# Reordered Strassen-style projection products: block 0 merged into one sequence, deferred vector adds moved, PSUM pools re-laid after the bank change

A Trainium2 kernel in Tile, reviewed for correctness before it was run.

## The reference

~~~python
import numpy as np
import jax
import jax.numpy as jnp
def _softmax(x, axis=-1):
    return jax.nn.softmax(x, axis=axis)
def _gelu(x):
    return jax.nn.gelu(x, approximate=True)
def _silu(x):
    return jax.nn.silu(x)
def _sigmoid(x):
    return jax.nn.sigmoid(x)
def _layernorm(x, axis=-1, eps=1e-05):
    m = jnp.mean(x, axis=axis, keepdims=True)
    v = jnp.var(x, axis=axis, keepdims=True)
    return (x - m) / jnp.sqrt(v + eps)
def _scatter_add(tgt, idx, src, axis=0):
    return tgt.at[idx].add(src)
def _segment_sum(src, seg, n):
    return jax.ops.segment_sum(src, seg, n)
kernel_name = 'mk_prb_d1_jaxref_r4_309c20'
def setup_inputs(seed: int=0):
    np.random.seed(seed)
    _w = jnp.asarray
    def _L0_attn_setup():
        import jax, jax.numpy as jnp
        import numpy as np
        B, T, C = (8, 256, 512)
        def wkv(time_decay, time_first, k, v):
            w = -jnp.exp(time_decay)
            u = time_first
            b, t, c = k.shape
            k_t = jnp.transpose(k, (1, 0, 2))
            v_t = jnp.transpose(v, (1, 0, 2))
            def step(carry, kv):
                p, q, o = carry
                kt, vt = kv
                no = jnp.maximum(o, u + kt)
                A = jnp.exp(o - no)
                Bc = jnp.exp(u + kt - no)
                y = (A * p + Bc * vt) / (A * q + Bc)
                no2 = jnp.maximum(w + o, kt)
                A2 = jnp.exp(w + o - no2)
                B2 = jnp.exp(kt - no2)
                return ((A2 * p + B2 * vt, A2 * q + B2, no2), y)
            init = (jnp.zeros((b, c), k.dtype), jnp.zeros((b, c), k.dtype), jnp.full((b, c), -1e+38, k.dtype))
            _, y = jax.lax.scan(step, init, (k_t, v_t))
            return jnp.transpose(y, (1, 0, 2))
        key = jax.random.key(seed)
        k1, k2, k3, k4, k5 = jax.random.split(key, 5)
        x = jax.random.normal(k1, (B, T, C), dtype=jnp.float32)
        W_rvk = jax.random.normal(k2, (3 * C, C), dtype=jnp.float32) / np.sqrt(C).astype(np.float32)
        W_out = jax.random.normal(k3, (C, C), dtype=jnp.float32) / np.sqrt(C).astype(np.float32)
        time_decay = jax.random.normal(k4, (C,), dtype=jnp.float32) * 0.1
        time_first = jax.random.normal(k5, (C,), dtype=jnp.float32) * 0.1
        return {'x': x, 'W_rvk': W_rvk, 'W_out': W_out, 'time_decay': time_decay, 'time_first': time_first}
    _L0_attn_in = _L0_attn_setup()
    def _L0_ffn_setup():
        import jax, jax.numpy as jnp
        import numpy as np
        B, S, H = (2, 512, 512)
        INTER = 256
        N_ROUTED = 8
        ZERO = 4
        TOTAL = N_ROUTED + ZERO
        TOP_K = 2
        SCALE = 1.5
        key = jax.random.key(seed)
        k0, k1, k2, k3, k4, k5 = jax.random.split(key, 6)
        w = 0.02
        return {'hidden_states': jax.random.normal(k0, (B, S, H), jnp.float32), 'classifier_w': jax.random.normal(k1, (TOTAL, H), jnp.float32) * w, 'e_score_correction_bias': jax.random.normal(k2, (TOTAL,), jnp.float32) * w, 'gate_w': jax.random.normal(k3, (N_ROUTED, INTER, H), jnp.float32) * w, 'up_w': jax.random.normal(k4, (N_ROUTED, INTER, H), jnp.float32) * w, 'down_w': jax.random.normal(k5, (N_ROUTED, H, INTER), jnp.float32) * w}
    _L0_ffn_in = _L0_ffn_setup()
    _d = {'L0_attn_x': _L0_attn_in['x'], 'L0_attn_W_rvk': _L0_attn_in['W_rvk'], 'L0_attn_W_out': _L0_attn_in['W_out'], 'L0_attn_time_decay': _L0_attn_in['time_decay'], 'L0_attn_time_first': _L0_attn_in['time_first'], 'L0_ffn_classifier_w': _L0_ffn_in['classifier_w'], 'L0_ffn_e_score_correction_bias': _L0_ffn_in['e_score_correction_bias'], 'L0_ffn_gate_w': _L0_ffn_in['gate_w'], 'L0_ffn_up_w': _L0_ffn_in['up_w'], 'L0_ffn_down_w': _L0_ffn_in['down_w']}
    _x0 = _d['L0_attn_x']
    _d['L0_attn_x'] = jax.random.normal(jax.random.fold_in(jax.random.key(seed), 1), (1, 2048, 512), dtype=_x0.dtype)
    del _x0
    return _d
def reference(L0_attn_x, L0_attn_W_rvk, L0_attn_W_out, L0_attn_time_decay, L0_attn_time_first, L0_ffn_classifier_w, L0_ffn_e_score_correction_bias, L0_ffn_gate_w, L0_ffn_up_w, L0_ffn_down_w):
    def _L0_attn_ref(x, W_rvk, W_out, time_decay, time_first):
        import jax, jax.numpy as jnp
        import numpy as np
        B, T, C = (8, 256, 512)
        def wkv(time_decay, time_first, k, v):
            w = -jnp.exp(time_decay)
            u = time_first
            b, t, c = k.shape
            k_t = jnp.transpose(k, (1, 0, 2))
            v_t = jnp.transpose(v, (1, 0, 2))
            def step(carry, kv):
                p, q, o = carry
                kt, vt = kv
                no = jnp.maximum(o, u + kt)
                A = jnp.exp(o - no)
                Bc = jnp.exp(u + kt - no)
                y = (A * p + Bc * vt) / (A * q + Bc)
                no2 = jnp.maximum(w + o, kt)
                A2 = jnp.exp(w + o - no2)
                B2 = jnp.exp(kt - no2)
                return ((A2 * p + B2 * vt, A2 * q + B2, no2), y)
            init = (jnp.zeros((b, c), k.dtype), jnp.zeros((b, c), k.dtype), jnp.full((b, c), -1e+38, k.dtype))
            _, y = jax.lax.scan(step, init, (k_t, v_t))
            return jnp.transpose(y, (1, 0, 2))
        rvk = jnp.einsum('btc,dc->btd', x, W_rvk)
        r, v, k = jnp.split(rvk, 3, axis=-1)
        y = jax.nn.sigmoid(r) * wkv(time_decay, time_first, k, v)
        return jnp.einsum('btc,dc->btd', y, W_out)
    def _L0_ffn_ref(hidden_states, classifier_w, e_score_correction_bias, gate_w, up_w, down_w):
        import jax, jax.numpy as jnp
        import numpy as np
        B, S, H = (2, 512, 512)
        INTER = 256
        N_ROUTED = 8
        ZERO = 4
        TOTAL = N_ROUTED + ZERO
        TOP_K = 2
        SCALE = 1.5
        x = hidden_states
        total = classifier_w.shape[0]
        n_routed = gate_w.shape[0]
        logits = jnp.einsum('bsh,eh->bse', x, classifier_w)
        probs = jax.nn.softmax(logits, axis=-1)
        biased = probs + e_score_correction_bias
        _, idx = jax.lax.top_k(biased, TOP_K)
        rw = jnp.take_along_axis(probs, idx, axis=-1) * SCALE
        w_full = jnp.sum(jax.nn.one_hot(idx, total, dtype=x.dtype) * rw[..., None], axis=-2)
        g = jnp.einsum('bsh,eih->bsei', x, gate_w)
        u = jnp.einsum('bsh,eih->bsei', x, up_w)
        act = jax.nn.silu(g) * u
        expert_out = jnp.einsum('bsei,ehi->bseh', act, down_w)
        out = jnp.einsum('bse,bseh->bsh', w_full[..., :n_routed], expert_out)
        out = out + x * jnp.sum(w_full[..., n_routed:], axis=-1, keepdims=True)
        return out
    x = L0_attn_x
    xn = _layernorm(x, axis=-1)
    x = x + _L0_attn_ref(xn, L0_attn_W_rvk, L0_attn_W_out, L0_attn_time_decay, L0_attn_time_first) + _L0_ffn_ref(xn, L0_ffn_classifier_w, L0_ffn_e_score_correction_bias, L0_ffn_gate_w, L0_ffn_up_w, L0_ffn_down_w)
    return x
~~~

## The kernel before

This version passed the check below.

Parts that the change does not touch are left out, as marked.

~~~python
from contextlib import ExitStack
import numpy as np
import concourse.bass as bass
import concourse.tile as tile
from concourse import mybir
from concourse._compat import with_exitstack
from concourse.masks import make_identity, make_upper_triangular
F32 = mybir.dt.float32
BF16 = mybir.dt.bfloat16
I32 = mybir.dt.int32
U16 = mybir.dt.uint16
AF = mybir.ActivationFunctionType
ALU = mybir.AluOpType
AX = mybir.AxisListType
SP = mybir.EngineType.SP
P = 128
T = 2048
C = 512
CC = C // P
TB = 512
NTB = T // TB
NJ = TB // P
NT = T // P
E = 8
ET = 12
INTER = 256
IC = INTER // P
SCALE = 1.5
EPS = 1e-5
LOW = -3.0e38
O_INIT = -1.0e38
MIXED = 2
GROUP = 32
TILES = 23
MIXED_AT = (3, 7)
MAX_TILES = 40
FAR = 8192.0
NV = 5
HALF = TB // 2
QW = 32
@with_exitstack
def layer(ctx: ExitStack, tc: tile.TileContext, x, w_rvk, w_out, decay, first, cls, ebias, gu, down, out):
    nc = tc.nc
    def pool(name, bufs, **kw):
        return ctx.enter_context(tc.tile_pool(name=name, bufs=bufs, **kw))
    const = pool("const", 1)
    keep = pool("keep", 1)
    xyp = pool("xy", 5)
    ewp = pool("ew", 3)
    gathered = pool("gathered", 3)
    rows = pool("rows", 3)
    basep = pool("base", 3)
    small = pool("small", 2)
    kvp = pool("kv", 5)
    erp = pool("er", 6)
    sump = pool("sums", 1)
    five = pool("five", 2)
    dram = pool("dram", 1, space=bass.MemoryType.DRAM)
    psum = dict(space=bass.MemoryType.PSUM)
    ps_o = pool("ps_o", 2, **psum)
    early = ExitStack()
    ps_mm, ps_gu, ps_tr = (
        early.enter_context(tc.tile_pool(name=name, bufs=2, **psum)) for name in ("ps_mm", "ps_gu", "ps_tr")
    )
    banks = {}
    def change_banks():
        early.close()
        for name, n in (("gu", 1), ("p2", 1), ("p1", 2), ("p3", 1), ("pr", 1)):
            banks[name] = pool(f"ps_{name}", n, **psum)
    def bank(name, label, shape=(TB,)):
        return banks[name].tile([P, *shape], F32, tag=name, name=label)
    routing = ExitStack()
    rp = routing.enter_context(tc.tile_pool(name="route", bufs=1))
    xs = dram.tile([T, C], F32, tag="xs", name="xs")
    xt = {}
    def load_x(b):
        if b < 3:
            t = ewp.tile([P, NJ, C], F32, tag="gw", name=f"x{b}")
        else:
            t = xyp.tile([P, NJ, C], F32, tag="xy", name=f"x{b}")
        for j in range(NJ):
            i = b * NJ + j
            nc.sync.dma_start(t[:, j, :], x[i * P : (i + 1) * P, :])
            xt[i] = t[:, j, :]
    wrvk_sb = {}
    def load_w(n):
        wrvk_sb[n] = keep.tile([P, CC, C], F32, tag=f"wrvk{n}", name=f"wrvk{n}")
        nc.sync.dma_start(wrvk_sb[n], w_rvk[n])
    load_x(0)
    load_w(0)
    cls_sb = const.tile([P, CC, QW], F32, tag="cls", name="cls_sb")
    nc.sync.dma_start(cls_sb, cls)
    load_x(1)
    load_x(2)
    load_x(3)
    load_w(2)
    load_w(1)
    bias_sb = const.tile([P, ET], F32, tag="bias", name="bias_sb")
    nc.sync.dma_start(bias_sb, ebias.partition_broadcast(P))
    wdec = const.tile([P, CC], F32, tag="wdec", name="wdec")
    nc.sync.dma_start(wdec, decay)
    first_sb = const.tile([P, CC], F32, tag="first", name="first_sb")
    nc.sync.dma_start(first_sb, first)
    wout_sb = keep.tile([P, CC, C], F32, tag="wout", name="wout_sb")
# ... lines 105 to 109 left out
    ones = const.tile([P, P], BF16, tag="ones", name="ones")
    nc.vector.memset(ones, 1.0)
    blank = basep.tile([P, C], F32, tag="base", name="blank")
    nc.gpsimd.memset(blank, 0.0)
    def begin_output():
        nc.gpsimd.tensor_copy(spare[:, 1:2], mx[:, 0:1])
        for b in range(NTB):
            bs = slice(b * TB, (b + 1) * TB)
            nc.gpsimd.dma_start(out[bs, :], x[bs, :])
        nc.gpsimd.dma_start(out[T:, :], blank)
    ident = const.tile([P, P], F32, tag="ident", name="ident")
    make_identity(nc, ident)
    eps_sb = const.tile([P, 2], F32, tag="eps", name="eps_sb")
    nc.gpsimd.memset(eps_sb[:, 0:1], EPS)
    halves = const.tile([P, 2, ET], F32, tag="halves", name="halves")
    by_half = ident.rearrange("p (t c e) -> p t c e", t=2, c=2)
    nc.gpsimd.tensor_add(halves, by_half[:, :, 0, :ET], by_half[:, :, 1, :ET])
    before = const.tile([P, P], BF16, tag="before", name="before")
    make_upper_triangular(nc, before, 1.0, diag=False)
    rank = const.tile([P, ET], F32, tag="rank", name="rank")
    for n in range(ET):
        nc.gpsimd.memset(rank[:, n : n + 1], float(ET - n))
    def iota(shape, pattern, cm, tag, dt, base=0):
        i32 = rp.tile([P, *shape], I32, tag=f"{tag}_i", name=f"{tag}_i")
        nc.gpsimd.iota(i32, pattern=pattern, base=base, channel_multiplier=cm)
        t = const.tile([P, *shape], dt, tag=tag, name=tag)
        nc.gpsimd.tensor_copy(t, i32)
# ... lines 137 to 145 left out
    vals = rp.tile([P, 2, NT // 2, NV, 2], BF16, tag="vals", name="vals")
# ... lines 147 to 150 left out
    one8 = rp.tile([P, E], F32, tag="one8", name="one8")
    nc.gpsimd.memset(one8, 1.0)
    hotb = rp.tile([P, NT + 1, E], BF16, tag="hotb", name="hotb")
    nc.gpsimd.memset(hotb[:, NT, :], 0.0)
    state = []
    for c in range(CC):
        s = const.tile([P, 5], F32, tag=f"state{c}", name=f"state{c}")
# ... lines 158 to 161 left out
    mv = const.tile([P, NT, 2], F32, tag="mv", name="mv")
    rstd = const.tile([P, NT], F32, tag="rstd", name="rstd")
    shift = const.tile([P, NT], F32, tag="shift", name="shift")
    xnT = {}
    pl = ps_o.tile([P, NT, ET], F32, tag="o", name="pl")
    def norm(b, js=range(NJ)):
# ... lines 168 to 170 left out
        for j in js:
            i = b * NJ + j
            st = small.tile([P, 6], F32, tag="st", name=f"st{i}")
# ... lines 174 to 176 left out
        ve = small.tile([P, n], F32, tag="ve", name=f"ve{tag}")
        nc.vector.tensor_scalar_add(ve, var, EPS)
        sd = small.tile([P, n], F32, tag="sd", name=f"sd{tag}")
        nc.scalar.activation(sd, var, AF.Sqrt, bias=eps_sb[:, 0:1])
        r0 = small.tile([P, n], F32, tag="r0", name=f"r0{tag}")
        nc.vector.reciprocal(r0, sd)
        sq = small.tile([P, n], F32, tag="sq", name=f"sq{tag}")
# ... lines 184 to 197 left out
    def turn_block(b, js=range(NJ)):
        if js[0] == 0:
            xnT[b] = xyp.tile([P, CC, TB], F32, tag="xy", name=f"xnT{b}")
        cols = slice(js[0] * P, (js[-1] + 1) * P)
        for c in range(CC):
            if c % 2 == 0:
                pt = ps_tr.tile([P, TB], F32, tag="tr", name=f"pt{b}_{c}_{js[0]}")
            else:
                pt = ps_gu.tile([P, TB], F32, tag="gu", name=f"pt{b}_{c}_{js[0]}")
# ... lines 207 to 210 left out
    def half_r(c, h):
        if h == 0:
            first_r[c] = ps_mm.tile([P, TB], F32, tag="mm", name=f"pr0_{c}")
# ... lines 214 to 223 left out
        if h == 1:
            kvr[0, c, "r"] = erp.tile([P, TB], F32, tag="r", name=f"r0_{c}")
            nc.scalar.copy(kvr[0, c, "r"], first_r[c])
    lgs = {}
    def logits(b):
        lg = ps_tr.tile([P, HALF], F32, tag="tr", name=f"lg{b}")
# ... lines 230 to 240 left out
        lgs[b] = rows.tile([P, HALF], F32, tag="rb", name=f"lgs{b}")
# ... lines 242 to 249 left out
    def project_r(b, c):
        n = f"{b}_{c}"
        ps = ps_mm.tile([P, TB], F32, tag="mm", name=f"pr{n}")
        for k in range(CC):
# ... lines 254 to 260 left out
            if k < CC - 1:
                yield
        kvr[b, c, "r"] = erp.tile([P, TB], F32, tag="r", name=f"r{n}")
        nc.scalar.copy(kvr[b, c, "r"], ps)
        yield
    def scan(b, c):
        n = f"{b}_{c}"
# ... lines 268 to 270 left out
        if c == 0:
            yT[b] = xyp.tile([P, CC, TB], F32, tag="xy", name=f"yT{b}")
        obv = wk1.tile([P, 5, TB + 1], F32, tag="obv", name=f"obv{n}")
        nc.vector.tensor_copy(obv[:, :, 0:1], s.unsqueeze(2))
        o, bs, bvs = (obv[:, m, 0:TB] for m in range(3))
        o2, b2, bv, sq, sp = (obv[:, m, 1 : TB + 1] for m in range(5))
        nc.vector.tensor_tensor_scan(o2, w.to_broadcast([P, TB]), k, s[:, 0:1], ALU.add, ALU.max)
        a2 = wk1.tile([P, TB], F32, tag="a2", name=f"a2{n}")
        nc.vector.scalar_tensor_tensor(a2, o, w, k, ALU.add, ALU.subtract)
        yield
        nc.scalar.activation(b2, a2, AF.Relu)
        nc.scalar.activation(a2, a2, AF.Relu, scale=-1.0)
        nc.scalar.activation(b2, b2, AF.Exp, scale=-1.0)
        nc.scalar.activation(a2, a2, AF.Exp, scale=-1.0)
        yield
        v = kvr[b, c, "v"]
        nc.vector.tensor_mul(bv, b2, v)
# ... lines 288 to 294 left out
        nc.vector.scalar_tensor_tensor(num, bv, cf, sp, ALU.mult, ALU.add)
        yield
        if b + 1 < NTB:
            nc.scalar.copy(s.unsqueeze(2), obv[:, :, TB : TB + 1])
        def divide(h):
            hs = slice(h * HALF, (h + 1) * HALF)
# ... lines 301 to 303 left out
        for h in range(2):
            divisions.append(lambda h=h: divide(h))
            if (b, c) in units[-3:]:
                divide_some(len(divisions))
                yield
    divisions = []
    def divide_some(n):
        for _ in range(min(n, len(divisions))):
            divisions.pop(0)()
    wsum = {}
    left, owed = {}, []
    def weights(m, k):
        return wrvk_sb[m][:, 2 * k : 2 * k + 2, :]
    def sum_weights():
        for n in (2, 3, 4):
            wsum[n] = sump.tile([P, 2, C], F32, tag=f"T{n}", name=f"T{n}")
# ... lines 320 to 329 left out
    def sum_r_weights(first):
        def new(n):
            t = sump.tile([P, TB], F32, tag=f"R{n}", name=f"R{n}")
# ... lines 333 to 345 left out
    def sum_tokens(b, n):
        S = {}
        if b in left:
            S = left[b]
        left[b] = S
        S[n] = sump.tile([P, 2, HALF], F32, tag=f"S{n}", name=f"S{n}_{b}")
# ... lines 352 to 380 left out
    def sevens(b, c, with_r):
        n = f"{b}_{c}"
        t, ps = {}, {}
        def place(pool_, name, c_, role):
            t[role] = kvr[b, c_, name] = pool_.tile([P, TB], F32, tag=name, name=f"{name}{b}_{c_}")
            return t[role]
        def at(m):
            which = {2: "p2", 3: "p3", 5: "p3"}.get(m, "p1")
            if with_r and which != "p2":
                ps.setdefault("pr", None)
                if ps["pr"] is None:
                    ps["pr"] = bank("pr", f"pr{n}")
                h = which == "p3"
                return ps["pr"][:, h * HALF : (h + 1) * HALF]
            if m in (1, 2, 5) and not banks:
                pool_, tag = {"p1": (ps_mm, "mm"), "p2": (ps_gu, "gu"), "p3": (ps_tr, "tr")}[which]
                ps[which] = pool_.tile([P, TB], F32, tag=tag, name=f"{which}_{n}")
            elif m in (1, 2, 5):
                ps[which] = bank(which, f"{which}{'r' if with_r else ''}_{n}")
            return ps[which][:, :HALF]
        def multiply(m):
# ... lines 402 to 404 left out
                rows_ = lambda k: w[:, k, c // 2, :]
            else:
                a, w = factors(b, m)
                rows_ = lambda k: w[:, k, c * P : (c + 1) * P]
            first = m in (1, 2) or (m == 5 and not with_r)
            for k in range(2):
                nc.tensor.matmul(
                    dst,
                    rows_(k),
                    a[:, k, :],
                    start=(first and k == 0),
                    stop=(k == 1),
                    skip_group_check=True,
                )
            return dst
        def next_sums(*ns):
            if c == CC - 1 and 0 < b < NTB - 1:
                for m in ns:
                    owe(lambda m=m: sum_tokens(b + 1, m))
        pool_, k_at, v_at = (erp, ("r", c + 1), ("r", c)) if with_r else (kvp, ("k", c), ("v", c))
        def m1():
            src = multiply(1)
            nc.scalar.copy(place(pool_, *k_at, "k")[:, :HALF], src)
        def m6():
            src = multiply(6)
            nc.scalar.copy(place(pool_, *v_at, "v")[:, :HALF], src)
        def m5():
            src = multiply(5)
            if (b, c) in ((0, 2), (0, 3)):
                t["more"] = sump.tile([P, TB], F32, tag=f"R{2 * c - 2}", name=f"more{n}")
            else:
                t["more"] = five.tile([P, TB], F32, tag="more", name=f"more{'r' if with_r else ''}{n}")
            nc.scalar.copy(t["more"][:, HALF:], src)
        def m2():
            src = multiply(2)
            owe(lambda: nc.vector.tensor_add(t["k"][:, :HALF], t["k"][:, :HALF], src))
        def m7():
            src = multiply(7)
            nc.scalar.copy(t["v"][:, HALF:], src)
        def m4():
            src = multiply(4)
            nc.scalar.copy(t["k"][:, HALF:], src)
        def m3():
            src = multiply(3)
            nc.scalar.copy(t["more"][:, :HALF], src)
            owe(lambda: nc.vector.tensor_add(t["v"], t["v"], t["more"]))
        return {1: m1, 2: m2, 3: m3, 4: m4, 5: m5, 6: m6, 7: m7}, next_sums
    def first_pair(c, order):
        A, _ = sevens(0, c, False)
        B, _ = sevens(0, c + 1, False)
        for name in order.split():
            {"A": A, "B": B}[name[0]][int(name[1])]()
            yield
    def pair(b, c):
        A, _ = sevens(b, c, False)
        B, next_sums = sevens(b, c + 1, False)
        R, _ = sevens(b, c, True)
        order = "A1 A5 R1 A6 A2 R5 A7 A3 R6 A4 B1 R2 B5 B6 R7 B3 B7 R3 B2 B4 R4".split()
        done = set()
        for name in order:
            while owed and owed[0][0] <= clock[0]:
                owed.pop(0)[1]()
            {"A": A, "B": B, "R": R}[name[0]][int(name[1])]()
            done.add(name)
            for m, users in ((1, "B5 R5"), (2, "B6 R6"), (3, "B7 R7"), (4, "B3 R3")):
                if name in users and set(users.split()) <= done:
                    next_sums(m)
            clock[0] += 1
            yield
    clock = [0]
    def owe(work):
        owed.append((clock[0] + 2, work))
    def emit_owed(force=False):
        while owed and (force or not head):
            owed.pop(0)[1]()
    head = True
    units = [(b, c) for b in range(NTB) for c in range(CC)]
    def whole(gen):
        for _ in gen:
            pass
    def all_products():
        for c in (2, 3):
            yield from project_r(0, c)
        yield from first_pair(0, "A1 B1 A2 A6 B6 B2 A7 B7 A5 B5 A4 B4 A3 B3")
        yield from first_pair(2, "A1 B1 A5 A6 B6 B5 A7 B7 A3 A4 B4 B3 A2 B2")
        change_banks()
        for b in range(1, NTB):
            for c in range(0, CC, 2):
                yield from pair(b, c)
        emit_owed()
    products = all_products()
    def fill(n):
        for _ in range(n):
            next(products, None)
    def emit(n, at=0):
        for _ in range(n):
            owed.pop(at)[1]()
    manual = ExitStack()
    manual.enter_context(tc.manual_schedule())
    warm = ps_mm.tile([P, TB], F32, tag="mm", name="warm")
    for _ in range(20):
        nc.tensor.matmul(
            warm, ones, ones.unsqueeze(1).to_broadcast([P, TB // P, P]), start=True, stop=True
        )
    early_js, late_js = range(NJ // 2), range(NJ // 2, NJ)
    norm(0, early_js)
    turn_block(0, early_js)
    norm(0, late_js)
    half_r(0, 0)
    half_r(1, 0)
    turn_block(0, late_js)
    for b in range(NTB):
        if b + 1 < NTB:
            norm(b + 1)
        else:
            sum_weights()
            for n in range(1, 5):
                sum_tokens(0, n)
        if b == 0:
            half_r(0, 1)
        else:
            fill(1)
        logits(b)
        if b == 0:
            half_r(1, 1)
        fill(1)
        if b + 1 < NTB:
            turn_block(b + 1)
        add_halves(b)
    def wide(tag, n=1):
        shape = [P, NT, ET] if n == 1 else [P, n, NT, ET]
        return rp.tile(shape, F32, tag=tag, name=tag)
    def narrow(tag):
        return rp.tile([P, NT], F32, tag=tag, name=tag)
# ... lines 539 to 560 left out
        nc.vector.tensor_tensor(h, biased, per_expert(top), ALU.is_equal)
        nc.vector.tensor_tensor(h, h, per_tile(rank), ALU.mult)
        at = narrow("at")
        nc.vector.tensor_reduce(at, h, AX.X, ALU.max)
        nc.vector.tensor_tensor(h, h, per_expert(at), ALU.is_equal)
    best(0)
    nc.vector.scalar_tensor_tensor(biased, hot[:, 0], LOW, biased, ALU.mult, ALU.add)
    best(1)
    nc.vector.tensor_add(hotb[:, :NT, :], hot[:, 0, :, :E], hot[:, 1, :, :E])
    fill(9)
    pc = ps_o.tile([P, NT + 1, E], F32, tag="o", name="pc")
    nc.tensor.matmul(
        pc, ones, hotb[:, NT, :].unsqueeze(1).to_broadcast([P, NT + 1, E]), start=True, stop=False
    )
    for j in range(NT):
        nc.tensor.matmul(
            pc[:, j + 1 :, :],
            ones,
            hotb[:, j, :].unsqueeze(1).to_broadcast([P, NT - j, E]),
            start=False,
            stop=False,
        )
    nc.tensor.matmul(pc, before, hotb, start=False, stop=True)
    hot8 = rp.tile([P, 2, NT, E], F32, tag="hot8", name="hot8")
    nc.vector.tensor_copy(hot8, hot[:, :, :, :E])
    real = rp.tile([P, 2, NT], F32, tag="real", name="real")
    nc.vector.tensor_reduce(real, hot8, AX.X, ALU.add)
    far = rp.tile([P, 2, NT], F32, tag="far", name="far")
    nc.vector.tensor_scalar(far, real, -FAR, FAR, ALU.mult, ALU.add)
    nc.vector.tensor_tensor(hot, hot, probs.unsqueeze(1).to_broadcast([P, 2, NT, ET]), ALU.mult)
    wts = rp.tile([P, 2, NT], F32, tag="wts", name="wts")
    nc.vector.tensor_reduce(wts, hot[:, :, :, :E], AX.X, ALU.add)
    nc.vector.tensor_scalar_mul(wts, wts, 0.5 * SCALE)
    pairs = wts.rearrange("p m (j a) -> p m j a", a=2)
    for n in range(3):
        nc.vector.tensor_copy(vals[:, :, :, 2 + n, :], pairs)
        if n < 2:
            nc.vector.tensor_sub(pairs, pairs, vals[:, :, :, 2 + n, :])
    def narrow8(tag, dt=F32):
        return rp.tile([P, E], dt, tag=tag, name=tag)
    sum_first_weights()
    up_i = narrow8("up_i", I32)
    nc.vector.tensor_scalar(up_i, pc[:, NT, :], GROUP - 1.0, 0.0, ALU.add, ALU.max)
    split_i = const.tile([P, 2, E], I32, tag="split_i", name="split_i")
    nc.vector.tensor_single_scalar(split_i[:, 0, :], up_i, 2 * T - P, ALU.bitwise_and)
    nc.vector.tensor_single_scalar(split_i[:, 1, :], up_i, P - GROUP, ALU.bitwise_and)
    split = rp.tile([P, 2, E], F32, tag="split", name="split")
    nc.vector.tensor_copy(split, split_i)
    whole_places, rest_places = split[:, 0, :], split[:, 1, :]
    single = narrow8("single")
    nc.vector.tensor_single_scalar(single, rest_places, float(GROUP), ALU.is_equal)
    turns = const.tile([P, 2, E], F32, tag="turns", name="turns")
    taken = const.tile([P, 2, E], F32, tag="taken", name="taken")
    nc.vector.tensor_tensor_scan(turns[:, 1, :], one8, single, 0.0, ALU.mult, ALU.add)
    nc.vector.scalar_tensor_tensor(taken[:, 1, :], turns[:, 1, :], float(MIXED), single, ALU.is_le, ALU.mult)
    cand = narrow8("cand")
    nc.vector.scalar_tensor_tensor(cand, rest_places, 0.0, taken[:, 1, :], ALU.is_gt, ALU.subtract)
    nc.vector.tensor_tensor_scan(turns[:, 0, :], one8, cand, 0.0, ALU.mult, ALU.add)
    nc.vector.scalar_tensor_tensor(taken[:, 0, :], turns[:, 0, :], float(MIXED), cand, ALU.is_le, ALU.mult)
# ... lines 620 to 623 left out
    nc.vector.tensor_tensor_scan(ends, one8, need, float(MIXED * P), ALU.mult, ALU.add)
    base = narrow8("base")
    nc.vector.tensor_sub(base, ends, need)
    pos = rp.tile([P, NT, E], F32, tag="pos", name="pos")
    nc.vector.tensor_tensor(pos, pc[:, :NT, :], per_tile(base, E), ALU.add)
    there = rp.tile([P, 2, E], F32, tag="there", name="there")
    nc.vector.scalar_tensor_tensor(there[:, 0, :], turns[:, 0, :], -1.0, taken[:, 0, :], ALU.add, ALU.mult)
# ... lines 631 to 636 left out
    here = narrow8("here")
    nc.vector.tensor_add(here, whole_places, base)
    nc.vector.tensor_mul(here, here, mixed)
    nc.vector.scalar_tensor_tensor(here, there[:, 0, :], float(P), here, ALU.mult, ALU.subtract)
    moved = rp.tile([P, NT, E], F32, tag="moved", name="moved")
# ... lines 642 to 644 left out
    picked = rp.tile([P, 2, NT, E], F32, tag="picked", name="picked")
# ... lines 646 to 648 left out
    slot = rp.tile([P, 2, NT], F32, tag="slot", name="slot")
    nc.vector.tensor_reduce(slot, picked, AX.X, ALU.add)
    slot_i = const.tile([P, 2, NT], I32, tag="slot_i", name="slot_i")
    nc.vector.tensor_copy(slot_i, slot)
    low_i = rp.tile([P, 2, NT], I32, tag="low_i", name="low_i")
    nc.vector.tensor_single_scalar(low_i, slot_i, P - 1, ALU.bitwise_and)
    low = rp.tile([P, 2, NT], BF16, tag="low", name="low")
    nc.vector.tensor_copy(low, low_i)
    high_b = rp.tile([P, 2, NT], BF16, tag="high_b", name="high_b")
    nc.vector.tensor_sub(far, far, low)
    nc.vector.tensor_add(high_b, far, slot)
    def place_tiles():
        later = rp.tile([P, MAX_TILES, E - 1], F32, tag="later", name="later")
# ... lines 662 to 667 left out
        which = rp.tile([P, MAX_TILES + 1], F32, tag="which", name="which")
        nc.vector.tensor_reduce(which[:, :MAX_TILES], later, AX.X, ALU.add)
        nc.vector.tensor_scalar_mul(which[:, MAX_TILES:], ends[:, E - 1 :], 1.0 / P)
        which_i = const.tile([P, MAX_TILES + 1], I32, tag="which_i", name="which_i")
        nc.vector.tensor_copy(which_i, which)
        return which_i
    NK = 2 * NT
    pi = ps_o.tile([P, NV, MAX_TILES], F32, tag="o", name="pi")
    fill(16)
    H = NT // 2
    def in_pairs(a, m):
        return a[:, m].rearrange("p (j a) -> p j a", a=2)
    tok0 = ewp.tile([P, H, NV, MAX_TILES, 2], BF16, tag="gw", name="tok0")
    tok1 = ewp.tile([P, H, NV, MAX_TILES, 2], BF16, tag="gw", name="tok1")
    lowhot = ewp.tile([P, NK // 2, P, 2], BF16, tag="gw", name="lowhot")
    for m, tok in enumerate((tok0, tok1)):
# ... lines 684 to 686 left out
            lane.unsqueeze(1).to_broadcast([P, H, P, 2]),
            in_pairs(low, m).unsqueeze(2).to_broadcast([P, H, P, 2]),
            ALU.is_equal,
        )
        hh = rp.tile([P, H, MAX_TILES, 2], BF16, tag="hh", name=f"hh{m}")
        nc.vector.tensor_tensor(
            hh,
            tiles128.unsqueeze(1).to_broadcast([P, H, MAX_TILES, 2]),
            in_pairs(high_b, m).unsqueeze(2).to_broadcast([P, H, MAX_TILES, 2]),
            ALU.is_equal,
        )
        nc.vector.tensor_tensor(
            tok,
            hh.unsqueeze(2).to_broadcast([P, H, NV, MAX_TILES, 2]),
            vals[:, m].unsqueeze(3).to_broadcast([P, H, NV, MAX_TILES, 2]),
            ALU.mult,
        )
        for j in range(NT):
            k = m * NT + j
            nc.tensor.matmul(
                pi,
                lowhot[:, k // 2, :, k % 2],
                tok[:, j // 2, :, :, j % 2],
                start=(k == 0),
                stop=(k == NK - 1),
            )
        if m == 0:
            fill(2)
    which_i = place_tiles()
    emit(2)
    nc.vector.tensor_scalar_mul(wdec, wdec, -1.0)
    cfac = const.tile([P, CC], F32, tag="cfac", name="cfac")
    nc.vector.tensor_add(cfac, first_sb, wdec)
    nc.scalar.activation(cfac, cfac, AF.Exp)
    zero = rp.tile([P, 2, NT], F32, tag="zero", name="zero")
    nc.vector.tensor_reduce(zero, hot[:, :, :, E:], AX.X, ALU.add)
    zw = const.tile([P, NT], F32, tag="zw", name="zw")
    nc.vector.tensor_add(zw, zero[:, 0], zero[:, 1])
    nc.vector.tensor_scalar_mul(zw, zw, SCALE)
    pis = rp.tile([P, NV, MAX_TILES], F32, tag="pis", name="pis")
    nc.vector.tensor_copy(pis, pi)
    token = const.tile([P, MAX_TILES], F32, tag="token", name="token")
    nc.vector.scalar_tensor_tensor(token, pis[:, 0], float(P), pis[:, 1], ALU.mult, ALU.add)
    token_i = const.tile([P, MAX_TILES], I32, tag="token_i", name="token_i")
    nc.vector.tensor_scalar(token_i, token, -float(P), 0.0, ALU.add, ALU.max)
    empty = const.tile([P, MAX_TILES], F32, tag="empty", name="empty")
    nc.vector.tensor_scalar(empty, token, float(P), spare[:, 0:1], ALU.is_lt, ALU.mult)
    to_i = const.tile([P, MAX_TILES], I32, tag="to_i", name="to_i")
    nc.vector.scalar_tensor_tensor(to_i, token, -float(P), empty, ALU.add, ALU.add)
    wplace = const.tile([P, MAX_TILES], F32, tag="wplace", name="wplace")
    nc.vector.tensor_add(wplace, pis[:, 3], pis[:, 4])
    nc.vector.tensor_add(wplace, wplace, pis[:, 2])
    def mixed_tiles():
        nonlocal late_i, owner_i
        late = const.tile([P, 1 + MIXED], F32, tag="late", name="late")
        nc.vector.tensor_single_scalar(late[:, 0:1], tok_p, float(P - GROUP), ALU.is_ge)
        nc.vector.tensor_add(late[:, 1:], token[:, :MIXED], empty[:, :MIXED])
        nc.vector.tensor_scalar(late[:, 1:], late[:, 1:], spare[:, 0:1], late[:, 0:1], ALU.subtract, ALU.mult)
        late_i = const.tile([P, MIXED], I32, tag="late_i", name="late_i")
        nc.vector.tensor_scalar(late_i, late[:, 1:], spare[:, 0:1], -float(P), ALU.add, ALU.add)
        turn8 = const.tile([P, 2, E], F32, tag="turn8", name="turn8")
        nc.vector.tensor_mul(turn8, turns, taken)
        owns = const.tile([P, MIXED, 2, E], F32, tag="owns", name="owns")
# ... lines 750 to 758 left out
        owner = const.tile([P, MIXED, 2], F32, tag="owner", name="owner")
        nc.vector.tensor_reduce(owner, owns, AX.X, ALU.add)
        owner_i = const.tile([P, MIXED, 2], I32, tag="owner_i", name="owner_i")
# ... lines 762 to 764 left out
    seq = list(range(MIXED, TILES))
    for m, at in enumerate(MIXED_AT):
        seq.insert(at, m)
    def column(i):
        return seq[i] if i < TILES else 0
    def is_mixed(i):
        return i < TILES and seq[i] < MIXED
    parts = [(i, h) for i in range(TILES) for h in range(1 + is_mixed(i))]
    ahead = [sum(p[0] < i for p in parts) for i in range(TILES + 1)]
    def gather(i, token=token_i):
        xg = gathered.tile([P, C], F32, tag="xg", name=f"xg{i}")
# ... lines 776 to 782 left out
    def fetch(i, h=0, which=None):
# ... lines 784 to 793 left out
        w = ewp.tile([P, CC, 2 * INTER], F32, tag="gw", name=f"gw{i}_{h}")
        nc.sync.dma_start(w, gu[bass.ds(e, 1)].rearrange("o p c n -> p (o c) n"))
        s = st.setdefault(i, {"w": [], "e": [], "d": []})
        s["w"].append(w)
        s["e"].append(e)
    def fetch_down(i, h=0):
        d = ewp.tile([P, IC, C], F32, tag="dw", name=f"dw{i}_{h}")
# ... lines 801 to 803 left out
    def fetch_parts(what, i):
        while fetched[what] < min(ahead[i] + 3, len(parts)):
            (fetch if what == "w" else fetch_down)(*parts[fetched[what]])
            fetched[what] += 1
    def product(i, out_, lhs, rhs, c, last):
        if not is_mixed(i):
            nc.tensor.matmul(out_, lhs[:, c, :], rhs[0][:, c, :], start=(c == 0), stop=(c == last))
            return
# ... lines 812 to 821 left out
    def turn(i):
        pt = bank("gu", f"px{i}", (CC, P))
        for c in range(CC):
            nc.tensor.transpose(pt[:, c, :], st[i]["xg"][:, c * P : (c + 1) * P], ident)
        xgT = wk1.tile([P, CC, P], F32, tag="xgT", name=f"xgT{i}")
        nc.scalar.copy(xgT, pt)
        st[i]["xgT"] = xgT
    def flip(i):
        xp = wk1.tile([P, 2, C], U16, tag="xp", name=f"xp{i}")
        nc.scalar.copy(xp, st[i]["xg"].bitcast(U16).rearrange("p (c h) -> p h c", h=2))
        xq = ex_p.tile([P, 2 * CC, P], U16, tag="xq", name=f"xq{i}")
        nc.sync.dma_start_transpose(xq, xp.rearrange("p h c -> p (h c)"))
        st[i]["xq"] = xq
    def unite(i):
        xgT = wk1.tile([P, CC, P], F32, tag="xgT", name=f"xgT{i}")
# ... lines 837 to 841 left out
    def up(i, cs):
        if 0 in cs:
            st[i]["pg"] = bank("gu", f"pg{i}", (2, INTER))
        pg = st[i]["pg"]
        xgT, w = st[i]["xgT"], st[i]["w"]
# ... lines 847 to 859 left out
    def activate(i):
        pg = st[i]["pg"]
        act = ex_p.tile([P, INTER], F32, tag="act", name=f"act{i}")
# ... lines 863 to 865 left out
        st[i]["act"] = act
        if not is_mixed(i):
            st[i]["actT"] = act.rearrange("p (c t) -> p c t", c=IC)
    def turn_act(i):
        pt = ps_o.tile([P, IC, P], F32, tag="o", name=f"pa{i}")
        for c in range(IC):
            nc.tensor.transpose(pt[:, c, :], st[i]["act"][:, c * P : (c + 1) * P], ident)
        actT = wk1.tile([P, IC, P], F32, tag="actT", name=f"actT{i}")
        nc.scalar.copy(actT, pt)
        st[i]["actT"] = actT
    def finish(i, weight=wplace, to=to_i):
        po = ps_o.tile([P, C], F32, tag="o", name=f"po{i}")
        for c in range(IC):
            product(i, po, st[i]["actT"], st[i]["d"], c, IC - 1)
        yo = rows.tile([P, C], F32, tag="rb", name=f"yo{i}")
# ... lines 881 to 897 left out
    def scatter_held():
        while held:
            held.pop()()
    def first_half(i, n):
        fetch_parts("w", i)
        up(i, (0, 1))
        if i > 0 and is_mixed(i - 1):
            turn_act(i - 1)
        up(i, (2, 3))
# ... lines 907 to 920 left out
    def read_xn(b, js=range(NJ)):
        if b >= NTB - 2:
            t = ewp.tile([P, NJ, C], F32, tag="gw", name=f"xrows{b}")
        for j in js:
# ... lines 925 to 927 left out
            else:
                xrows[i] = basep.tile([P, C], F32, tag="base", name=f"xrow{i}")
            nc.sync.dma_start(xrows[i], xs[i * P : (i + 1) * P, :])
    def read_out(b):
        t = xyp.tile([P, NJ, C], F32, tag="xy", name=f"orows{b}")
# ... lines 933 to 943 left out
    def attention(b, js=range(NJ)):
        divide_some(len(divisions))
        for j in js:
            i = b * NJ + j
            if i >= (NTB - 2) * NJ - 2 and (j >= 2 if i in orows else j % 2 == 1):
                po = bank("p1", f"pw{i}")
            else:
                po = ps_o.tile([P, C], F32, tag="o", name=f"pw{i}")
            if i == NT - 1:
                for h, ph in enumerate((po, bank("p3", "pw_last"))):
                    hs = slice(h * C // 2, (h + 1) * C // 2)
                    for c in range(CC):
# ... lines 956 to 961 left out
                        )
                        yield
                    nc.vector.tensor_add(orows[i][:, hs], orows[i][:, hs], ph[:, : C // 2])
                    nc.sync.dma_start(out[i * P : (i + 1) * P, hs], orows[i][:, hs])
                continue
            for c in range(CC):
# ... lines 968 to 970 left out
                    wout_sb[:, c, :],
                    start=(c == 0),
                    stop=(c == CC - 1),
                )
                yield
            if i in orows:
                nc.vector.tensor_add(orows[i], orows[i], po)
                nc.sync.dma_start(out[i * P : (i + 1) * P, :], orows[i])
            else:
                nc.vector.scalar_tensor_tensor(
                    xrows[i], xrows[i], zw[:, i : i + 1], po, ALU.mult, ALU.add
                )
                added.append(i)
                if j % 2 == 1 and i < (NTB - 2) * NJ - 2:
                    accumulate()
    routing.close()
    wk1 = pool("wk1", 1)
    ex_p = pool("exp", 2)
    gather(0)
    gather(1)
    which_late = const.tile([P, 1], I32, tag="which_late", name="which_late")
    nc.gpsimd.tensor_copy(which_late[0:1, :], which_i[0:1, column(1) : column(1) + 1])
    gather(2)
    fetch(0)
    fetch(1, 0, which_late[0:1, 0:1])
    for i in range(2):
        fetch_down(i)
        fetched["w"] += 1
        fetched["d"] += 1
    fill(3)
    sum_tokens(1, 1)
    emit(1)
    sum_tokens(1, 2)
    emit(1)
    sum_r_weights(True)
    sum_tokens(1, 3)
    emit(2)
    sum_tokens(1, 4)
    sum_r_weights(False)
    emit(2)
    mixed_tiles()
    head = False
    fill(9)
    turn(0)
    flip(1)
    stages = [scan(*u) for u in units]
    DONE = 7 + 9 + 16 + 2 + 12
    STEPS = 2 * CC + 7 * CC + 21 * (len(units) - CC) // 2
    UNIT = 16.5
    after = {10: (0, 0), 12: (0, 1), 16: (0, 2), 18: (0, 3), 26: (1, 0), 28: (1, 1), 35: (1, 2), 36: (1, 3)}
    groups = -(-(STEPS - DONE) // CC) + len(after)
    total = groups * 3.43 + TILES * 5.2
    table = []
    def plan(at, what, *args):
        table.append((at, iter([(what, *args)]) if callable(what) else what))
    for at in (-1, 3, 5, 10, 11.5):
        plan(at, stages[0])
    for u in range(1, len(units)):
        for at in (0, 5, 7.5, 12, 14):
            plan((u - 1) * UNIT + 10.5 + at, stages[u])
    plan(3, gather, 3)
    one = total / groups / CC
    for m in range(groups):
        if m in after:
            b, j = after[m]
            group = attention(b, [j])
            plan(CC * m * one - 16, read_xn, b, [j])
            plan(CC * (m + 1) * one + 1, group)
        else:
            group = products
        for k in range(CC):
            plan((CC * m + k) * one, group)
    last = max(set(range(groups)) - set(after))
    plan(CC * (last + 1) * one + 1, products)
    spread = (total - 12) / TILES
    for i in range(TILES):
        plan(4 + spread * i, first_half, i, TILES)
        plan(4 + spread * (i + 0.6), second_half, i, TILES)
    plan(6 + spread * (TILES - 1), read_xn, NTB - 2)
    plan(7 + spread * TILES, read_xn, NTB - 1)
    plan(3 + spread * TILES, finish, TILES - 1)
    for _, work in sorted(table, key=lambda entry: entry[0]):
        todo = next(work, None)
        if todo:
            todo[0](*todo[1:])
    whole(attention(NTB - 2))
    manual.close()
    count = nc.values_load(
        which_i[0:1, MAX_TILES : MAX_TILES + 1],
        min_val=0,
        max_val=MAX_TILES,
        skip_runtime_bounds_check_because="a sum of E counts of at most 16, with 4096 places in all",
    )
    with tc.If(count > TILES):
        with tc.For_i(TILES, MAX_TILES, 1) as i:
# ... lines 1066 to 1068 left out
            ):
                cols[name] = small.tile([P, 1], dt, tag=f"col_{name}", name=f"col_{name}")
# ... lines 1071 to 1084 left out
):
    import concourse.bacc as bacc
    from concourse.bass_utils import run_bass_kernel_spmd
    def arr(a):
        return np.asarray(a)
# ... lines 1090 to 1093 left out
    laid = {
# ... lines 1095 to 1100 left out
        "ebias": arr(L0_ffn_e_score_correction_bias),
        "gu": np.concatenate([gate, up], axis=3),
        "down": arr(L0_ffn_down_w).reshape(E, C, IC, P).transpose(0, 3, 2, 1),
    }
    nc = bacc.Bacc("TRN2", target_bir_lowering=False, num_devices=1, dynamic_dma_scratch_size=4096)
    arrays, args = {}, []
    for name, a in laid.items():
        a = np.ascontiguousarray(a)
        arrays[f"in_{name}_dram"] = a
        args.append(
            nc.dram_tensor(f"in_{name}_dram", a.shape, mybir.dt.from_np(a.dtype), kind="ExternalInput").ap()
        )
    args.append(nc.dram_tensor("out_0_dram", (T + P, C), F32, kind="ExternalOutput").ap())
# ... lines 1114 to 1118 left out
~~~

## The change

The seven-product projections of the first token block are merged from two column pairs into one interleaved sequence of four. The tensor engine then waits less on PSUM evacuation and on deferred vector adds. The adds are issued earlier during routing, and the last two are held back into the planned phase, with their scratch tiles moved to the `base` pool. The first pair of block 1 gets an order that starts with products needing no precomputed sums, and the late PSUM pools are laid out so that its first product lands on banks that come free early.

~~~diff
--- before.py
+++ after.py
@@ -64,9 +64,9 @@
     )
     banks = {}
     def change_banks():
         early.close()
-        for name, n in (("gu", 1), ("p2", 1), ("p1", 2), ("p3", 1), ("pr", 1)):
+        for name, n in (("p1", 2), ("pr", 1), ("p2", 1), ("p3", 1), ("gu", 1)):
             banks[name] = pool(f"ps_{name}", n, **psum)
     def bank(name, label, shape=(TB,)):
         return banks[name].tile([P, *shape], F32, tag=name, name=label)
     routing = ExitStack()
@@ -430,9 +430,9 @@
             nc.scalar.copy(place(pool_, *v_at, "v")[:, :HALF], src)
         def m5():
             src = multiply(5)
             if (b, c) in ((0, 2), (0, 3)):
-                t["more"] = sump.tile([P, TB], F32, tag=f"R{2 * c - 2}", name=f"more{n}")
+                t["more"] = basep.tile([P, TB], F32, tag="base", name=f"more{n}")
             else:
                 t["more"] = five.tile([P, TB], F32, tag="more", name=f"more{'r' if with_r else ''}{n}")
             nc.scalar.copy(t["more"][:, HALF:], src)
         def m2():
@@ -448,22 +448,24 @@
             src = multiply(3)
             nc.scalar.copy(t["more"][:, :HALF], src)
             owe(lambda: nc.vector.tensor_add(t["v"], t["v"], t["more"]))
         return {1: m1, 2: m2, 3: m3, 4: m4, 5: m5, 6: m6, 7: m7}, next_sums
-    def first_pair(c, order):
-        A, _ = sevens(0, c, False)
-        B, _ = sevens(0, c + 1, False)
+    def first_four():
+        steps = {name: sevens(0, c, False)[0] for c, name in enumerate("ABCD")}
+        order = "A1 B1 A2 A6 B6 B2 A7 B7 A4 B4 C2 C1 D1 A5 D2 B5 C6 D6 A3 C7 B3 D7 C5 D5 C4 D4 C3 D3"
         for name in order.split():
-            {"A": A, "B": B}[name[0]][int(name[1])]()
+            steps[name[0]][int(name[1])]()
             yield
     def pair(b, c):
         A, _ = sevens(b, c, False)
         B, next_sums = sevens(b, c + 1, False)
         R, _ = sevens(b, c, True)
         order = "A1 A5 R1 A6 A2 R5 A7 A3 R6 A4 B1 R2 B5 B6 R7 B3 B7 R3 B2 B4 R4".split()
+        if (b, c) == (1, 0):
+            order = "A1 R1 A2 A5 A6 R2 A3 A7 R5 R6 A4 B1 R7 R3 B6 B5 R4 B7 B3 B2 B4".split()
         done = set()
         for name in order:
-            while owed and owed[0][0] <= clock[0]:
+            while not head and owed and owed[0][0] <= clock[0]:
                 owed.pop(0)[1]()
             {"A": A, "B": B, "R": R}[name[0]][int(name[1])]()
             done.add(name)
             for m, users in ((1, "B5 R5"), (2, "B6 R6"), (3, "B7 R7"), (4, "B3 R3")):
@@ -484,10 +486,9 @@
             pass
     def all_products():
         for c in (2, 3):
             yield from project_r(0, c)
-        yield from first_pair(0, "A1 B1 A2 A6 B6 B2 A7 B7 A5 B5 A4 B4 A3 B3")
-        yield from first_pair(2, "A1 B1 A5 A6 B6 B5 A7 B7 A3 A4 B4 B3 A2 B2")
+        yield from first_four()
         change_banks()
         for b in range(1, NTB):
             for c in range(0, CC, 2):
                 yield from pair(b, c)
@@ -586,8 +587,9 @@
     real = rp.tile([P, 2, NT], F32, tag="real", name="real")
     nc.vector.tensor_reduce(real, hot8, AX.X, ALU.add)
     far = rp.tile([P, 2, NT], F32, tag="far", name="far")
     nc.vector.tensor_scalar(far, real, -FAR, FAR, ALU.mult, ALU.add)
+    emit(2)
     nc.vector.tensor_tensor(hot, hot, probs.unsqueeze(1).to_broadcast([P, 2, NT, ET]), ALU.mult)
     wts = rp.tile([P, 2, NT], F32, tag="wts", name="wts")
     nc.vector.tensor_reduce(wts, hot[:, :, :, :E], AX.X, ALU.add)
     nc.vector.tensor_scalar_mul(wts, wts, 0.5 * SCALE)
@@ -712,9 +714,9 @@
             )
         if m == 0:
             fill(2)
     which_i = place_tiles()
-    emit(2)
+    emit(4)
     nc.vector.tensor_scalar_mul(wdec, wdec, -1.0)
     cfac = const.tile([P, CC], F32, tag="cfac", name="cfac")
     nc.vector.tensor_add(cfac, first_sb, wdec)
     nc.scalar.activation(cfac, cfac, AF.Exp)
@@ -996,22 +998,21 @@
     for i in range(2):
         fetch_down(i)
         fetched["w"] += 1
         fetched["d"] += 1
+    fill(2)
+    late = [owed.pop(0)[1] for _ in range(2)]
     fill(3)
     sum_tokens(1, 1)
-    emit(1)
     sum_tokens(1, 2)
     emit(1)
+    sum_tokens(1, 3)
+    sum_tokens(1, 4)
     sum_r_weights(True)
-    sum_tokens(1, 3)
-    emit(2)
-    sum_tokens(1, 4)
     sum_r_weights(False)
-    emit(2)
     mixed_tiles()
     head = False
-    fill(9)
+    fill(7)
     turn(0)
     flip(1)
     stages = [scan(*u) for u in units]
     DONE = 7 + 9 + 16 + 2 + 12
@@ -1028,8 +1029,10 @@
     for u in range(1, len(units)):
         for at in (0, 5, 7.5, 12, 14):
             plan((u - 1) * UNIT + 10.5 + at, stages[u])
     plan(3, gather, 3)
+    for work in late:
+        plan(9, work)
     one = total / groups / CC
     for m in range(groups):
         if m in after:
             b, j = after[m]
~~~

## The check

The check is the build for the chip, then a run in the instruction-level simulator with its race detector on. The run must end, and the outputs must be finite and agree with the reference within bounds. The ways it can end:

A. it passes
B. a data race: two accesses to the same memory (SBUF, PSUM or DRAM) that nothing orders, a PSUM bank conflict among them
C. a semaphore race: a wait that different increments can meet, or an increment or clear that is not ordered with a wait and can change what the wait sees
D. deadlock or hang: instructions wait on each other for ever, whether the build finds the cycle, the simulator stops, or the run times out
E. NaN or inf turns up in an output or on the way
F. wrong values: finite, but they differ from the reference by more than the check allows
G. a read of memory that was never written or still holds another tile's data, or an access out of bounds
H. the build refuses the kernel: no space, an operand or instruction that the hardware rules do not allow, or a check of the builder such as low-precision accumulation
I. the chip stops the program with an error

## The review, before the run

**Step counts.** `DONE` is still 7+9+16+2+12 = 46, because fill(2)+fill(3)+fill(7) = 12. That is 8 r steps, 28 steps of `first_four` and 10 of `pair(1, 0)`. The new orders hold 28 and 21 names, each product once per column.

**Deferred adds against `emit`.**
- fill(9) ends at B7 and owes A2, B2. The new `emit(2)` after `far` takes exactly those.
- fill(16) runs A4 to D5 and owes C2, D2, A3, B3. fill(2) runs C4, D4 and owes nothing, so `emit(4)` matches.
- The next fill(2) owes C3, D3, which become `late`. `owed` is then empty.
- fill(3) runs A1 R1 A2 of `pair(1, 0)`. `emit(1)` takes A2.
- No pop meets an empty list, and `late` holds the intended pair.

**Accumulation order.** p1 needs 1, 6, 7, 4 and p3 needs 5 before 3. A, B, C, D and the new A, B, R orders all keep this. R5 has `start=False` on the second half of `pr`. R1 comes first and, by the Trainium skill's "PSUM — Partial Sum Buffer", its start clears the whole bank's bits, so R5 overwrites and then accumulates. C2 before C1 is harmless: `t["k"]` is looked up only in the add, after C1.

**The tightest place: A3 before A7 in `pair(1, 0)`.** The add `t["v"] += t["more"]` needs A7's copy. A3 runs at clock 6 and is due at 8. At clock 7 only R2's add (due 7) is released, then A7 runs. A3's add is emitted at clock 8, after A7's copy. In the new orders the other columns have 7 before 3.

**Early PSUM slots (2 each).**
- mm: A4, B4 copy out before C1, D1.
- gu: the A2, B2 adds are emitted before C2, D2.
- tr: A3, B3 copy before C5, D5.

At `change_banks()` no remaining add reads an early bank, since the `late` adds read only SBUF. The new pools still total six banks beside `ps_o`.

**Late PSUM slots.** p2: A2's add comes before R2, and R2's at clock 7 before B2 at 19. p3: A3's copy at 6, B5 at 15. p1: two banks for A and B. pr: R1 to R4 ends at 16, and the next R1 is at 23.

**SBUF slots.**
- `five` (2): A3 and B3 of block 0 are added in `emit(4)` before pair A5 and R5. A's `more` is freed at clock 8, before B5 at 15. R's is freed at 15, before the next A5 at 22.
- `base` (3): `blank`, `more0_2`, `more0_3`. The first `xrow` load is planned at about 4·10·1.67−16 ≈ 50.6, while the `late` adds are at 9. `blank` needs only its output DMA. Shapes agree, as TB = C = 512.
- `kv`: B1 at about 1.67 follows the first scan stage at −1. B6 at about 6.7 follows the v read at 5.
- Block 1's S tiles reuse block 0's single slots. All readers of the latter, through D3, are already issued.

**Scan inputs.** v of (0,2) and (0,3) is complete at 9. scan(0,2) starts at 27. `plan(9, work)` wraps the lambda as a one-element tuple, which the loop calls correctly.

**Cross-engine cycles.** Vector's `emit(2)` waits on fill(9) products, none of which needs later vector work. `emit(4)` waits only on fill(16), whose inputs (T1, S, the gu slots) are produced earlier on vector. A5 of block 1 waits for S1, whose writer waits only for D5. No cycle was found.

**Least trust.** R1 now runs before `sum_r_weights`. It uses raw weights, but the selecting lines are not shown. If raw views were registered inside that function the build would fail. Products 1 and 2 need no sum, so this is unlikely. `late` is local in `mixed_tiles`, so the new name does not clash.

**Numerics** are unchanged: the same sums in the same association.

A 86%, B 2%, C 1%, D 4%, E 1%, F 2%, G 1%, H 3%, I 0%.

Forecast: A

## The result

The version passed the check.

## An earlier try

An earlier version of this change deadlocked:

~~~text
DeadlockException: Deadlock detected!
Tile xg3_1067 (needed by I-1070, InstDMACopy from kernel.py::778) is waiting for a slot of tag 'xg' of pool 'gathered' (bufs=3); all of that tag's slots are held by xg0_912, xg1_916, xg2_922.
Tile k1_1_977 (needed by I-978, InstTensorCopy from kernel.py::427) is waiting for a slot of tag 'k' of pool 'kv' (bufs=5); all of that tag's slots are held by k0_0_643, k0_1_648, k0_2_773, k0_3_778, k1_0_967.
If the tiles on a line above must be live at the same time, raise bufs= for their tag or give some of them another tag.
  line 1111, in kernel: with tile.TileContext(nc) as tc:
~~~

From that version to this one:

~~~diff
--- before.py
+++ after.py
@@ -455,19 +455,19 @@
         for name in order.split():
             steps[name[0]][int(name[1])]()
             yield
     def pair(b, c):
         A, _ = sevens(b, c, False)
         B, next_sums = sevens(b, c + 1, False)
         R, _ = sevens(b, c, True)
         order = "A1 A5 R1 A6 A2 R5 A7 A3 R6 A4 B1 R2 B5 B6 R7 B3 B7 R3 B2 B4 R4".split()
         if (b, c) == (1, 0):
-            order = "A1 R1 B1 A2 A5 A6 B6 A3 A7 B7 B5 A4 B2 R6 B4 R5 R7 B3 R2 R3 R4".split()
+            order = "A1 R1 A2 A5 A6 R2 A3 A7 R5 R6 A4 B1 R7 R3 B6 B5 R4 B7 B3 B2 B4".split()
         done = set()
         for name in order:
             while not head and owed and owed[0][0] <= clock[0]:
                 owed.pop(0)[1]()
             {"A": A, "B": B, "R": R}[name[0]][int(name[1])]()
             done.add(name)
             for m, users in ((1, "B5 R5"), (2, "B6 R6"), (3, "B7 R7"), (4, "B3 R3")):
                 if name in users and set(users.split()) <= done:
                     next_sums(m)
@@ -993,45 +993,51 @@
     which_late = const.tile([P, 1], I32, tag="which_late", name="which_late")
     nc.gpsimd.tensor_copy(which_late[0:1, :], which_i[0:1, column(1) : column(1) + 1])
     gather(2)
     fetch(0)
     fetch(1, 0, which_late[0:1, 0:1])
     for i in range(2):
         fetch_down(i)
         fetched["w"] += 1
         fetched["d"] += 1
-    fill(6)
-    for n in range(1, 5):
-        sum_tokens(1, n)
-    emit(2)
+    fill(2)
+    late = [owed.pop(0)[1] for _ in range(2)]
+    fill(3)
+    sum_tokens(1, 1)
+    sum_tokens(1, 2)
+    emit(1)
+    sum_tokens(1, 3)
+    sum_tokens(1, 4)
     sum_r_weights(True)
     sum_r_weights(False)
     mixed_tiles()
     head = False
-    fill(6)
+    fill(7)
     turn(0)
     flip(1)
     stages = [scan(*u) for u in units]
     DONE = 7 + 9 + 16 + 2 + 12
     STEPS = 2 * CC + 7 * CC + 21 * (len(units) - CC) // 2
     UNIT = 16.5
     after = {10: (0, 0), 12: (0, 1), 16: (0, 2), 18: (0, 3), 26: (1, 0), 28: (1, 1), 35: (1, 2), 36: (1, 3)}
     groups = -(-(STEPS - DONE) // CC) + len(after)
     total = groups * 3.43 + TILES * 5.2
     table = []
     def plan(at, what, *args):
         table.append((at, iter([(what, *args)]) if callable(what) else what))
     for at in (-1, 3, 5, 10, 11.5):
         plan(at, stages[0])
     for u in range(1, len(units)):
         for at in (0, 5, 7.5, 12, 14):
             plan((u - 1) * UNIT + 10.5 + at, stages[u])
     plan(3, gather, 3)
+    for work in late:
+        plan(9, work)
     one = total / groups / CC
     for m in range(groups):
         if m in after:
             b, j = after[m]
             group = attention(b, [j])
             plan(CC * m * one - 16, read_xn, b, [j])
             plan(CC * (m + 1) * one + 1, group)
         else:
             group = products
~~~

## Which parts matter

Each of these was run through the same check:

- the change without its part at lines 68 to 68 (from `for name, n in (("gu", 1), ("p2", 1), ("p1", 2), ("p3", 1), ("pr", 1))`) of the kernel before: passed the check

## Why

A place without slack is the `k` tag of `kvp = pool("kv", 5)`, and the earlier try shows what breaks it. `first_four` fills four of the five slots with `k0_0` to `k0_3`, and A1 of `pair(1, 0)` takes the fifth for `k1_0`. The next `k` tile is `k1_1`, written by the copy in B1. It needs `k0_0` to be released, and the shown readers of `k0_0` include the first stage of `scan(0, 0)`, which runs only in the planned table.

In the earlier try B1 was third in the order. The first `fill(6)` ran C3, D3, A1, R1, B1, A2, so B1's copy stood in the code before the table. The tool names exactly this: `k1_1_977` waits, and `k0_0_643` to `k0_3_778` and `k1_0_967` hold.

The rest of the cycle is counted from the code, taking `manual_schedule` to keep each engine in code order:
- The second `fill(6)` ran A5, A6, B6, A3, A7, B7.
- A3's add was due at clock 9 and so was emitted on the vector engine before B7, ahead of the scan.
- That add needs the copies of A3 and A7, which stand behind B1's copy on the scalar engine.
- So the scan could not reach its read of `k0_0`.

The `xg3` line fits the same cycle. B6 accumulates into the `p1` bank that B1's copy still had to read. `turn(0)`, a reader of `xg0`, stands behind B6 on the tensor engine.

The passing version has B1 at position 11. `fill(3)` and `fill(7)` run positions 0 to 9, so A4 is planned at 0 and B1 at about 1.67. Stage 0 of the scan is planned at −1, ahead of both. For `v`, A6 takes the fifth slot. B6 is planned at about 6.7, after the stage at 5 that reads `v0_0`. For `er`, `r0_0` to `r0_3` plus R1 and R6 fill six of six slots before the table.

The deferred adds must match the `emit` counts:
- `emit(2)` takes A2 and B2, `emit(4)` takes C2, D2, A3 and B3, `late` takes C3 and D3, and `emit(1)` takes A2 of the new pair.
- A count one lower at `emit(4)` would leave B3 of block 0 for `late`, and two lower would leave A3 as well; then both `five` slots would stay held until the table while A5 of block 1 asks for one before it (not run).
- In `pair(1, 0)` A3 runs before A7, but its add is released at clock 8, after A7's copy at clock 7.

`late` is safe at 9. `scan(0, 2)` reads `v` in its stage at 34.5. An add planned after that would leave the scan with an incomplete `v` and no error from the build, since a write after a read is a legal order (not run). Its scratch tiles are now in `base`, where three slots hold `blank` and the two `more` tiles. The first `xrow` in that pool is loaded at about 50.6. On the old tags `R2` and `R4`, `sum_r_weights` would probably have asked for slots still held until 9 (not run; part of that function is left out).

The pool order in `change_banks` is not needed for correctness: the change without it passed.

The evidence does not settle which of the differences from the earlier try were needed, since the order, the fills, `late` and the `emit` between the `sum_tokens` calls changed together. Whether the new pool order saves time is not shown.

## On a chip

The pass covers the simulated order and the race detector. The Trainium skill's "PSUM — Partial Sum Buffer" says the chip does not arbitrate two engines on one bank and quadrant but reports an error, so the reuse of early banks after `change_banks` rests there on the generated waits. Nothing shown ran on a chip or gives a time.

## The review in hindsight

The forecast was right. The step that decided it is "B1 at about 1.67 follows the first scan stage at −1". That is the slot on which the earlier try deadlocked, and the review placed the fifth holder's successor against the read that frees a slot. The exact matching of `owed` against each `emit` was equally sound.

There is one real gap. The slot list never counts `erp = pool("er", 6)`. R1 and R6 both run before the table, as they did in the kernel before, which brings the `r` tag to six of six, so that pool had no slack either. The place it trusted least, R1 ahead of `sum_r_weights`, turned out harmless.

## What to carry to other kernels

When products are reordered across a phase boundary, count for each pool tag how many tiles are first written before the phase whose reads free the old ones. The write of the tile after the last slot waits for that read, so check on every engine involved that nothing the read stands behind also waits for that write. Follow the blocked copy further: work queued behind it on its engine can feed an add that stands ahead of the freeing read on another engine. When deferred work is popped by fixed counts, recount the queue at every pop.
